# Second attention operand buffer for the packed queries and keys, with a new key scratch layout and whole-batch packing

A Trainium2 kernel in raw Bass, reviewed for correctness before it was run.

## The reference

~~~python
import numpy as np
import jax
import jax.numpy as jnp
def _softmax(x, axis=-1):
    return jax.nn.softmax(x, axis=axis)
def _gelu(x):
    return jax.nn.gelu(x, approximate=True)
def _silu(x):
    return jax.nn.silu(x)
def _sigmoid(x):
    return jax.nn.sigmoid(x)
def _layernorm(x, axis=-1, eps=1e-05):
    m = jnp.mean(x, axis=axis, keepdims=True)
    v = jnp.var(x, axis=axis, keepdims=True)
    return (x - m) / jnp.sqrt(v + eps)
def _scatter_add(tgt, idx, src, axis=0):
    return tgt.at[idx].add(src)
def _segment_sum(src, seg, n):
    return jax.ops.segment_sum(src, seg, n)
kernel_name = 'mk_prb_d1_jaxref_r8_34d001'
def setup_inputs(seed: int=0):
    np.random.seed(seed)
    _w = jnp.asarray
    def _L0_attn_setup():
        import jax, jax.numpy as jnp
        import numpy as np
        B, T, D = (1, 256, 512)
        H, G = (32, 8)
        HD = D // H
        REP = H // G
        KV_DIM = 2 * HD * G
        key = jax.random.key(seed)
        k0, k1, k2, k3 = jax.random.split(key, 4)
        x = jax.random.normal(k0, (B, T, D), dtype=jnp.float32)
        Wq = jax.random.normal(k1, (D, D), dtype=jnp.float32) * 0.02
        Wkv = jax.random.normal(k2, (D, KV_DIM), dtype=jnp.float32) * 0.02
        Wo = jax.random.normal(k3, (D, D), dtype=jnp.float32) * 0.02
        bo = jnp.zeros((D,), dtype=jnp.float32)
        return {'x': x, 'Wq': Wq, 'Wkv': Wkv, 'Wo': Wo, 'bo': bo}
    _L0_attn_in = _L0_attn_setup()
    def _L0_ffn_setup():
        import jax, jax.numpy as jnp
        import numpy as np
        H = 512
        I = 256
        E = 16
        TOPK = 4
        SI = 256
        key = jax.random.key(seed)
        ks = jax.random.split(key, 9)
        s = 0.02
        return {'hidden_states': jax.random.normal(ks[0], (2, 256, H), dtype=jnp.float32), 'gate_w': jax.random.normal(ks[1], (E, H), dtype=jnp.float32) * s, 'bias': jnp.zeros((E,), dtype=jnp.float32), 'Wg': jax.random.normal(ks[2], (E, I, H), dtype=jnp.float32) * s, 'Wu': jax.random.normal(ks[3], (E, I, H), dtype=jnp.float32) * s, 'Wd': jax.random.normal(ks[4], (E, H, I), dtype=jnp.float32) * s, 'Sg': jax.random.normal(ks[5], (SI, H), dtype=jnp.float32) * s, 'Su': jax.random.normal(ks[6], (SI, H), dtype=jnp.float32) * s, 'Sd': jax.random.normal(ks[7], (H, SI), dtype=jnp.float32) * s}
    _L0_ffn_in = _L0_ffn_setup()
    _d = {'L0_attn_x': _L0_attn_in['x'], 'L0_attn_Wq': _L0_attn_in['Wq'], 'L0_attn_Wkv': _L0_attn_in['Wkv'], 'L0_attn_Wo': _L0_attn_in['Wo'], 'L0_attn_bo': _L0_attn_in['bo'], 'L0_ffn_gate_w': _L0_ffn_in['gate_w'], 'L0_ffn_bias': _L0_ffn_in['bias'], 'L0_ffn_Wg': _L0_ffn_in['Wg'], 'L0_ffn_Wu': _L0_ffn_in['Wu'], 'L0_ffn_Wd': _L0_ffn_in['Wd'], 'L0_ffn_Sg': _L0_ffn_in['Sg'], 'L0_ffn_Su': _L0_ffn_in['Su'], 'L0_ffn_Sd': _L0_ffn_in['Sd']}
    _x0 = _d['L0_attn_x']
    _d['L0_attn_x'] = jax.random.normal(jax.random.fold_in(jax.random.key(seed), 1), (4, 256, 512), dtype=_x0.dtype)
    del _x0
    return _d
def reference(L0_attn_x, L0_attn_Wq, L0_attn_Wkv, L0_attn_Wo, L0_attn_bo, L0_ffn_gate_w, L0_ffn_bias, L0_ffn_Wg, L0_ffn_Wu, L0_ffn_Wd, L0_ffn_Sg, L0_ffn_Su, L0_ffn_Sd):
    def _L0_attn_ref(x, Wq, Wkv, Wo, bo):
        import jax, jax.numpy as jnp
        import numpy as np
        B, T, D = (1, 256, 512)
        H, G = (32, 8)
        HD = D // H
        REP = H // G
        KV_DIM = 2 * HD * G
        b, t, d = x.shape
        q = jnp.dot(x, Wq).reshape(b, t, H, HD).transpose(0, 2, 1, 3)
        kv = jnp.dot(x, Wkv).reshape(b, t, G, 2, HD).transpose(2, 3, 0, 1, 4)
        k, v = (kv[:, 0], kv[:, 1])
        k = jnp.broadcast_to(k[:, :, None], (G, b, REP, t, HD)).reshape(b, H, t, HD)
        v = jnp.broadcast_to(v[:, :, None], (G, b, REP, t, HD)).reshape(b, H, t, HD)
        scores = jnp.einsum('bhqd,bhkd->bhqk', q, k)
        causal = jnp.triu(jnp.ones((t, t), dtype=bool), 1)
        scores = jnp.where(causal[None, None], -jnp.inf, scores)
        weights = jax.nn.softmax(scores * (1.0 / HD ** 0.5), axis=-1)
        ctx = jnp.einsum('bhqk,bhkd->bhqd', weights, v)
        ctx = ctx.transpose(0, 2, 1, 3).reshape(b, t, d)
        return jnp.dot(ctx, Wo) + bo
    def _L0_ffn_ref(hidden_states, gate_w, bias, Wg, Wu, Wd, Sg, Su, Sd):
        import jax, jax.numpy as jnp
        import numpy as np
        H = 512
        I = 256
        E = 16
        TOPK = 4
        SI = 256
        orig_shape = hidden_states.shape
        x = hidden_states.reshape(-1, orig_shape[-1])
        scores = jax.nn.sigmoid(x @ gate_w.T) + bias
        topk_w, topk_idx = jax.lax.top_k(scores, TOPK)
        topk_w = topk_w / (jnp.sum(topk_w, axis=-1, keepdims=True) + 1e-20)
        cw = jnp.sum(jax.nn.one_hot(topk_idx, E, dtype=x.dtype) * topk_w[..., None], axis=1)
        g = jnp.einsum('th,eih->eti', x, Wg)
        u = jnp.einsum('th,eih->eti', x, Wu)
        z = jax.nn.silu(g) * u
        zw = z * cw.T[:, :, None]
        out = jnp.einsum('eti,ehi->th', zw, Wd)
        out = out + jax.nn.silu(x @ Sg.T) * (x @ Su.T) @ Sd.T
        return out.reshape(orig_shape)
    x = L0_attn_x
    xn = _layernorm(x, axis=-1)
    x = x + _L0_attn_ref(xn, L0_attn_Wq, L0_attn_Wkv, L0_attn_Wo, L0_attn_bo) + _L0_ffn_ref(xn, L0_ffn_gate_w, L0_ffn_bias, L0_ffn_Wg, L0_ffn_Wu, L0_ffn_Wd, L0_ffn_Sg, L0_ffn_Su, L0_ffn_Sd)
    return x
_drawn_inputs = setup_inputs
def setup_inputs(seed=0):
    import zlib
    import numpy as np
    out = dict(_drawn_inputs(seed))
    spreads = {'L0_attn_bo': (0.0, 0.1), 'L0_ffn_bias': (0.0, 0.53)}
    factors = {'L0_attn_Wq': 8.0,
     'L0_ffn_gate_w': 4.329,
     'L0_ffn_Wg': 3.313,
     'L0_ffn_Wu': 3.262,
     'L0_ffn_Wd': 3.241}
    for name, (base, spread) in spreads.items():
        noise = np.random.default_rng([zlib.crc32(name.encode()), seed]).standard_normal(out[name].shape)
        drawn = base * np.exp(spread * noise) if base else spread * noise
        out[name] = jnp.asarray(drawn.astype(out[name].dtype))
    for name, factor in factors.items():
        out[name] = (out[name] * factor).astype(out[name].dtype)
    return out
~~~

## The kernel before

This version passed the check below.

Parts that the change does not touch are left out, as marked.

~~~python
from contextlib import ExitStack
import concourse.bass as bass
from concourse import mybir
F32 = mybir.dt.float32
F32R = mybir.dt.float32r
BF16 = mybir.dt.bfloat16
F16 = mybir.dt.float16
I32 = mybir.dt.int32
ALU = mybir.AluOpType
ACT = mybir.ActivationFunctionType
AX = mybir.AxisListType
P = 128
B, T, D = 4, 256, 512
NTOK = B * T
NT = NTOK // P
KD = D // P
H, G = 32, 8
HD = D // H
REP = H // G
QT = T // P
NE, TOPK, FI = 16, 4, 256
FK = FI // P
NSLOT = (TOPK * NTOK + (NE - TOPK) + NE * (P - 1)) // P
BESIDE = ((0, 1), (2,), (3,), (4, 5), (6,), (7, 8), (9,), (10, 11))
SPS = sum(len(s) for s in BESIDE)
assert B * SPS == NSLOT + 1 and SPS % 2 == 0
NCOL = 1 + NSLOT
WCOLS = KD * 2 * FI + FK * D
GUC = KD * 2 * FI
PARTS = (slice(0, GUC), slice(GUC, WCOLS))
HALVES = (slice(0, GUC // 2), slice(GUC // 2, GUC))
STEPS = HALVES + PARTS[1:]
VG = G * HD + NE
TERMS = ((0, 0), (1, 0), (2, 0), (0, 1), (1, 1), (0, 2))
QROWS = len(TERMS) * HD
MROWS = 2
VCOL = 3 * HD + 1
QF = H * HD // P
UNITS = 2 + 2 * B
EARLY = 4
SCALE = HD ** -0.5
BIG = 1.0e30
EPS = 1e-5
class Steps:
    def __init__(self, eng, sem):
        self.eng, self.sem, self.n = eng, sem, 0
    def did(self, instruction):
        instruction.then_inc(self.sem, 1)
        self.n += 1
    def wait(self):
        self.eng.wait_ge(self.sem, self.n)
def block_program(nc, x, wqk, wvg, wo, bo, ebias, wexp, out):
    xn_rows = nc.dram_tensor("xn_rows", [NTOK + P, D], F32, kind="Internal").ap()
    q_parts = nc.dram_tensor("q_parts", [B, HD, 3, H, T], BF16, kind="Internal").ap()
    k_parts = nc.dram_tensor("k_parts", [3, G, HD, NTOK], BF16, kind="Internal").ap()
    ctx = ExitStack()
    with ctx:
        def sb(name, shape, dt):
            return ctx.enter_context(nc.sbuf_tensor(name, shape, dt))
        def sem(name):
            return ctx.enter_context(nc.semaphore(name))
        xn = sb("xn", [P, NT, D], F32)
        xT = sb("xT", [P, KD, NTOK], F32)
        wraw = sb("wraw", [P, 2, WCOLS], F32)
        wsplit = sb("wsplit", [P, 2, 2, WCOLS], F32R)
        wqk_sb = sb("wqk_sb", [P, KD, (H + G) * HD], F32)
        wo_sb = sb("wo_sb", [P, KD, D], F32)
        bo_sb = sb("bo_sb", [P, D], F32)
# ... lines 69 to 135 left out
        def as_bf16(a, cols):
            return a.bitcast(BF16)[:, 0:cols]
        at_row = as_bf16(xflat[:, 2048:4096], 4096).rearrange("p (k t n) -> p k t n", k=TOPK, t=NT)
        at_col = as_bf16(xg[:, :, :].rearrange("p a d -> p (a d)"), 1536).rearrange("p (k t n) -> p k t n", k=TOPK, t=NT)
        col_token = as_bf16(xflat[:, 256:1792], 3072).rearrange("p (k t c n) -> p k t c n", k=TOPK, t=NT, n=NCOL)
        col_gate = (wo_sb[:, 0:3, :].rearrange("p k n -> p (k n)").bitcast(BF16)
                    .rearrange("p (k t c n) -> p k t c n", k=TOPK, t=NT, n=NCOL))
        col_gate3 = (plo[:, :, :].rearrange("p a n -> p (a n)").bitcast(BF16)[:, 1152:2688]
                     .rearrange("p (k t n) -> p k t n", k=TOPK, t=NT))
        psum = ctx.enter_context(nc.psum_tensor("psum", [P, 8, 512], F32))
        def bank(i, cols=512):
            return psum[:, i, 0:cols]
        def sems(names):
            return [sem(n) for n in names.split()]
        (const_ready, sqrt_in, sqrt_done, dve_step, pool_step, xn_ready, xnT_ps, xnT_sb, exp_table, vg_ps, vg_done,
         rexp_done, mask_ready, ranks_ps, slots_known, rows_set, cols_set, tokens_set, gates_set, table_ps, tab_ready,
         v_ready) = sems(
            "const_ready sqrt_in sqrt_done dve_step pool_step xn_ready xnT_ps xnT_sb exp_table vg_ps vg_done "
            "rexp_done mask_ready ranks_ps slots_known rows_set cols_set tokens_set gates_set table_ps tab_ready v_ready")
        (xt_ps, xt_high, xt_sb, gu_ps, th_done, z_done, zt_ps, zt_high, zt_sb, dn_ps, y_sb, shared_done,
         xs_high, xs_low, ws_high, ws_low, *w_ready_high_low) = sems(
            "xt_ps xt_high xt_sb gu_ps th_done z_done zt_ps zt_high zt_sb dn_ps y_sb shared_done "
            "xs_high xs_low ws_high ws_low gu_ready down_ready gu_high down_high gu_low down_low")
        w_ready, w_high, w_low = (w_ready_high_low[i:i + 2] for i in (0, 2, 4))
        (proj_ps, hi_done, rem_done, mid_done, lo_done, ones_set, max_ps, negm_done, negm_split, nmT_ps, nmT_sb, nm_in, st_ps, exp_done, masked,
         hi16_done, lo16_done, pv_ps, csum_done, ctx_done, ct_ps, ct_sb, wo_ps, att_sb, att_out) = sems(
            "proj_ps hi_done rem_done mid_done lo_done ones_set max_ps negm_done negm_split nmT_ps nmT_sb nm_in st_ps exp_done masked "
            "hi16_done lo16_done pv_ps csum_done ctx_done ct_ps ct_sb wo_ps att_sb att_out")
        wvg_in, wqk_in, wo_in, small_in = sems("wvg_in wqk_in wo_in small_in")
        x_in = [sem(f"x_in{i}") for i in range(4)]
        we_in = [[sem(f"{part}_in{i}") for i in range(2)] for part in ("gu", "down")]
        base_in = [sem(f"base_in{i}") for i in range(2)]
        stored = [sem(f"stored{i}") for i in range(2)]
        xg_in = [sem(f"xg_in{i}") for i in range(2)]
        y_out = [sem(f"y_out{i}") for i in range(2)]
        xn_stored = [sem(f"xn_stored{i}") for i in range(2)]
        parts_out = [sem(f"parts_out{i}") for i in range(2)]
        packed = [sem(f"packed{i}") for i in range(2)]
        def arrivals(e):
            return e // 2 + 1 + e % 2
        HALF_PACK = 6 * 16
        def unit_parts(u):
            return slice(2 * (u % 2), 2 * (u % 2) + 2)
        def units_out(u):
            return 16 if u < 2 else 16 + 32 * (u // 2)
        def unit_bank(u):
            return min(u, 3)
        U1 = NT + 1
        GU, XT, DN, PV = 5, 6, 7, 4
        ZB, NM = 3, PV
        WO = (PV, 3)
        TRB = (0, 1, GU, XT)
        block = ctx.enter_context(nc.Block())
        def pack_half(eng, half, b):
            heads = slice(H // 2 * half, H // 2 * (half + 1))
            groups = slice(G // 2 * half, G // 2 * (half + 1))
            for part, (first, terms) in enumerate(((0, 3), (3, 2), (5, 1))):
                rows = slice(HD * first, HD * (first + terms))
                eng.dma_start(q_pack[rows, heads, :].rearrange("r h t -> r (h t)"),
                              q_parts[b, :, 0:terms, heads, :].rearrange("r c h t -> r c (h t)")).then_inc(packed[half], 16)
                eng.dma_start(k_pack[rows, groups, :].rearrange("r c t -> r (c t)"),
                              k_parts[part, 2 * b + half, :, :].rearrange("r (a n) -> r a n", a=1)
                              .broadcast_to([HD, terms, NTOK])).then_inc(packed[half], 16)
        def q_rows(b, f):
            return q_parts[b, :, :, P // HD * f:P // HD * (f + 1), :].rearrange("r c h t -> h r c t")
        @block.sync
        def _(sp):
            for i in range(4):
                sp.dma_start(xn[:, 2 * i:2 * i + 2, :],
                             x[2 * i * P:(2 * i + 2) * P, :].rearrange("(t p) d -> p t d", p=P)).then_inc(x_in[i], 16)
            sp.dma_start(wvg_sb[:, :, :], wvg).then_inc(wvg_in, 16)
            sp.dma_start(ebias_sb[:, :], ebias.rearrange("(a n) -> a n", a=1).broadcast_to([P, NE])).then_inc(small_in, 16)
            sp.dma_start(bo_sb[:, :], bo.rearrange("(a n) -> a n", a=1).broadcast_to([P, D])).then_inc(small_in, 16)
            sp.dma_start(wqk_sb[:, :, :], wqk).then_inc(wqk_in, 16)
            def load_base(t):
                sp.dma_start(base[:, t % 2, :], x[t * P:(t + 1) * P, :]).then_inc(base_in[t % 2], 16)
            for part, cols in enumerate(PARTS):
                sp.dma_start(wraw[:, 1, cols], wexp[NE, :, cols]).then_inc(we_in[part][1], 16)
            for t in range(NT):
                sp.wait_ge(xn_ready, t + 1)
                sp.dma_start(xn_rows[t * P:(t + 1) * P, :], xn[:, t, :]).then_inc(xn_stored[t // 4], 16)
            load_base(0)
            load_base(1)
            def store_unit(u):
                sp.wait_ge(lo_done, u + 1)
                if u < 2:
                    sp.dma_start(k_parts[:, :, :, 2 * T * u:2 * T * (u + 1)].rearrange("c g r t -> (g r) c t"),
                                 parts[:, :, unit_parts(u), :].rearrange("p c f t -> p c (f t)")).then_inc(parts_out[u % 2], 16)
                else:
                    b, half = divmod(u - 2, 2)
                    for i in range(2):
                        sp.dma_start(q_rows(b, 2 * half + i), parts[:, :, 2 * (u % 2) + i, :]).then_inc(parts_out[u % 2], 16)
            for u in range(EARLY):
                store_unit(u)
            sp.wait_ge(parts_out[1], units_out(1))
            sp.wait_ge(parts_out[0], units_out(2))
            sp.wait_ge(ones_set, 1)
            pack_half(sp, 0, 0)
            sp.wait_ge(parts_out[1], units_out(3))
            pack_half(sp, 1, 0)
            for part, cols in enumerate(PARTS):
                sp.dma_start(wraw[:, 0, cols], wexp[0, :, cols]).then_inc(we_in[part][0], 16)
            sp.wait_ge(ws_low, len(STEPS))
            for part, cols in enumerate(PARTS):
                sp.dma_start(wraw[:, 1, cols], wexp[1, :, cols]).then_inc(we_in[part][1], 16)
            for t in range(NT):
                if EARLY + t < UNITS:
# ... lines 243 to 247 left out
                if t < 2:
                    sp.wait_ge(we_in[t][0], 16)
                    sp.sem_inc(w_ready[t], 1)
            def announce(part, e):
                sp.wait_ge(we_in[part][e % 2], 16 * arrivals(e))
                sp.sem_inc(w_ready[part], 1)
            def load(part, e):
                sp.wait_ge(w_low[part], (2 - part) * (e - 1))
                sp.dma_start(wraw[:, e % 2, PARTS[part]], wexp[e, :, PARTS[part]]).then_inc(we_in[part][e % 2], 16)
            sp.wait_ge(table_ps, 2)
            sp.dma_start(wo_sb[:, :, :], wo).then_inc(wo_in, 16)
            announce(0, 1)
            for e in range(2, NE):
                load(0, e)
                if e > 2:
                    announce(1, e - 2)
                announce(0, e)
                if e > 2:
                    load(1, e - 1)
# ... lines 267 to 270 left out
        def _(pool):
# ... lines 272 to 303 left out
            pool.sem_inc(const_ready, 1)
            pool.wait_ge(small_in, 32)
            half_rows = NTOK + P // 2
            pool.dma_start(out[NTOK:half_rows, :], bo_sb[0:P // 2, :]).then_inc(y_out[0], 16)
            pool.dma_start(out[half_rows:NTOK + P, :], bo_sb[P // 2:P, :]).then_inc(y_out[1], 16)
            pool.dma_start(xn_rows[NTOK:NTOK + P, :], bo_sb[:, :]).then_inc(att_out, 16)
            def third_part(u):
                pool.wait_ge(mid_done, u + 1)
                nc.gpsimd.tensor_tensor(parts[:, 2, unit_parts(u), :].rearrange("p f t -> p (f t)"), rest[u % 2],
                                        parts[:, 1, unit_parts(u), :].rearrange("p f t -> p (f t)"),
                                        ALU.subtract).then_inc(lo_done, 1)
            for u in range(EARLY):
                third_part(u)
            for k in range(TOPK):
                if k % 2 == 0:
                    third_part(EARLY + k // 2)
                pool.wait_ge(cols_set, k + 1)
                for c in range(2):
                    nc.gpsimd.tensor_tensor(col_token[:, k, :, c], at_col[:, k],
                                            token_b[:, c, :].rearrange("p (t a) -> p t a", a=1).broadcast_to([P, NT, NCOL]),
                                            ALU.mult).then_inc(tokens_set, 1)
            for k in range(TOPK):
                if k == 2:
                    third_part(EARLY + 2)
                for c in range(3):
                    nc.gpsimd.tensor_tensor(col_gate3[:, k] if c == 2 else col_gate[:, k, :, c], at_col[:, k],
                                            gate3[:, c, :, k:k + 1].broadcast_to([P, NT, NCOL]), ALU.mult).then_inc(gates_set, 1)
            for u in range(EARLY + 3, UNITS):
                third_part(u)
            pool.wait_ge(att_out, 16)
            pool.wait_ge(gates_set, 3 * TOPK)
            pool.wait_ge(tab_ready, 1)
            for each in xn_stored:
                pool.wait_ge(each, 8 * NT)
            def rows_of(s):
                return bass.IndirectOffsetOnAxis(ap=tab[:, s + 1, 0:1].bitcast(I32), axis=0)
            def gather(s, par, free):
                if free is not None:
                    pool.wait_ge(xt_ps, free)
                nc.gpsimd.indirect_dma_start(out=xg[:, par, :], out_offset=None, in_=xn_rows,
                                             in_offset=rows_of(s)).then_inc(xg_in[par], 16)
            def causal(b, g):
                pool.wait_ge(exp_done, G * b + g + 2)
                first = pexp[:, g % 2, 0:1024].rearrange("p (r q) -> p r q", r=REP)[:, :, 0:P]
                second = pexp[:, g % 2, 1024:1536].rearrange("p (r q) -> p r q", r=REP)
                for block_ in (first, second):
                    nc.gpsimd.affine_select(out=block_, in_=block_, compare_op=ALU.is_ge, fill=0.0, base=0,
                                            pattern=[[0, REP], [1, P]], channel_multiplier=-1).then_inc(masked, 1)
            def add_rows(b, j):
                s, par = SPS * b + (j - 1), 1 - j % 2
                pool.wait_ge(y_sb, s + 3)
                pool.wait_ge(y_out[1 - par], 8 * SPS * b + 16 * ((j + 1) // 2 + 1))
                if j == 0:
                    pool.wait_ge(att_out, 16 * b + 16)
                nc.gpsimd.indirect_dma_start(out=out, out_offset=rows_of(s), in_=ysb[:, par, :], in_offset=None,
                                             compute_op=ALU.add).then_inc(y_out[par], 16)
            def down_low(place, number):
                pool.wait_ge(w_high[1], number)
                nc.gpsimd.tensor_tensor(wsplit[:, place, 1, PARTS[1]], wraw[:, place, PARTS[1]],
                                        wsplit[:, place, 0, PARTS[1]].bitcast(F32), ALU.subtract).then_inc(w_low[1], 1)
# ... lines 364 to 369 left out
            def add_attention(b):
                pool.wait_ge(att_sb, QT * b + (QT + 1))
                pool.wait_ge(y_out[0], 8 * SPS * b + (8 * SPS + 16))
                pool.dma_start(out[T * b:T * (b + 1), :].rearrange("(t p) d -> p t d", p=P), att[:, :, :],
                               accum_op=ALU.add).then_inc(att_out, 16)
            def sequence(b, last):
                for g in range(G):
                    causal(b, g)
                    for j in BESIDE[g]:
                        if not (last and j + 3 >= SPS - 1):
                            gather(SPS * b + (j + 3), 1 - j % 2, SPS * b + (j + 2))
                        s = SPS * b + j
                        if 0 < s < NSLOT:
                            down_low_of(first_in(s))
                        add_rows(b, j)
                add_attention(b)
            gather(0, 0, None)
            gather(1, 1, None)
            gather(2, 0, 1)
            down_low(0, 1)
            pool.wait_ge(att_out, 16)
            for each in stored:
                pool.wait_ge(each, 8 * NT)
            for b in range(B):
                sequence(b, b == B - 1)
            pool.wait_ge(att_out, 16 * B + 16)
        @block.scalar
        def _(act):
            S = nc.scalar.activation
# ... lines 399 to 404 left out
            def xs_high_part(n):
                act.wait_ge(xnT_sb, n + 1)
                S(xgT[:, n % 2, 0, :, :], xT[:, :, n * P:(n + 1) * P], ACT.Copy).then_inc(xs_high, 1)
            def ws_high_part(i):
                act.wait_ge(we_in[i // 2][1], 16)
# ... lines 410 to 424 left out
            act.wait_ge(exp_table, 1)
            S(rt[:, 0, :, :], vg_sb[:, :, G * HD:VG], ACT.Exp, scale=-1.0).then_inc(rexp_done, 1)
            def high_part(u):
                act.wait_ge(proj_ps, u + 1)
                if u >= 2:
                    act.wait_ge(parts_out[u % 2], units_out(u - 2))
                S(parts[:, 0, unit_parts(u), :], bank(unit_bank(u)).rearrange("p (f t) -> p f t", f=2),
                  ACT.Copy).then_inc(hi_done, 1)
# ... lines 433 to 441 left out
            def tanh(n, par):
                act.wait_ge(gu_ps, n + 1 - (n >= U1) if isinstance(n, int) else n)
                if not isinstance(n, int) or n >= 2:
                    act.wait_ge(z_done, n - 1)
# ... lines 446 to 450 left out
            def x_high(s, par):
                act.wait_ge(xt_ps, s + 1)
                S(xgT[:, par, 0, :, :], bank(XT).rearrange("p (k n) -> p k n", k=KD), ACT.Copy).then_inc(xt_high, 1)
            def weights_high(place, number, cols, part):
                act.wait_ge(w_ready[part], number)
                S(wsplit[:, place, 0, cols], wraw[:, place, cols], ACT.Copy).then_inc(w_high[part], 1)
            def first_in(s):
                return act.value_load(where[0:1, 2, s + 1:s + 2], min_val=0, max_val=NE)
# ... lines 459 to 473 left out
            for n in range(NT):
# ... lines 475 to 478 left out
                tanh(n, n % 2)
                if EARLY + n < UNITS:
                    middle_part(EARLY + n)
                if n + 2 < NT:
                    xs_high_part(n + 2)
            z_high(NT - 1, 1, XT)
            def minus_maxima(idx, half):
                act.wait_ge(nmT_ps, idx + 1)
                S(negmT[:, :], psum[0:MROWS * QT * H // 2, NM if idx else 3, 0:P], ACT.Copy).then_inc(nmT_sb, 1)
                act.wait_ge(nmT_sb, idx + 1)
                act.dma_start(q_pack[QROWS:QROWS + MROWS, H // 2 * half:H // 2 * (half + 1), :]
                              .rearrange("p h (q c) -> p (h q) c", q=QT),
                              negmT[:, :]).then_inc(nm_in, 16)
            minus_maxima(0, 0)
            for i, cols in enumerate(STEPS):
                if i == 2:
                    act.wait_ge(dn_ps, NT)
                weights_high(0, 1, cols, i // 2)
            x_high(0, 0)
            act.wait_ge(slots_known, 1)
# ... lines 499 to 502 left out
            for i in range(2):
                act.wait_ge(parts_out[i], units_out(UNITS - 2 + i))
            def numerators(b, g):
                act.wait_ge(st_ps, G * b + g + 1)
# ... lines 507 to 511 left out
                act.wait_ge(pv_ps, G * b + g + 1)
                S(phi[:, g % 2, :], pexp[:, g % 2, :], ACT.Copy).then_inc(hi16_done, 1)
            def context_evac(b):
                for qt in range(QT):
                    act.wait_ge(ct_ps, QT * b + qt + 1)
                    S(ctxT[:, qt, :, :], bank(qt).rearrange("p (k n) -> p k n", k=KD), ACT.Copy).then_inc(ct_sb, 1)
            def sequence(b, last, ahead):
                for g in range(G):
                    numerators(b, g)
                    if g % 4 == 3 and not last:
                        pack_half(act, g // 4, b + 1)
                    for j in BESIDE[g]:
                        s, par = SPS * b + j, j % 2
                        here, number = ahead
                        z_high(s + (U1 - 1), 1 - par)
                        if s + 1 < NSLOT:
                            x_high(s + 1, 1 - par)
                            gate_up_high(number)
                        if j == BESIDE[g][-1] and (g == 3 or g == 7 and not last):
                            minus_maxima(2 * b + (g // 4 + 1), 1 - g // 4)
                        if s < NSLOT:
                            tanh(s + U1, par)
                        ahead = number, first_in(s + 2) if s + 2 < NSLOT else None
                        if j == BESIDE[g][0]:
                            high16(b, g)
                        if 0 < s < NSLOT:
                            down_high(here)
                        y_evac(b, j)
                context_evac(b)
                return ahead
            ahead = None, first_in(1)
            for b in range(B):
                ahead = sequence(b, b == B - 1, ahead)
        @block.vector
        def _(dve):
            own = Steps(dve, dve_step)
            V = nc.vector
            def op(ins):
# ... lines 550 to 573 left out
            def xs_low_part(n):
                dve.wait_ge(xs_high, n + 1)
                V.tensor_tensor(xgT[:, n % 2, 1, :, :], xT[:, :, n * P:(n + 1) * P],
                                xgT[:, n % 2, 0, :, :].bitcast(F32), ALU.subtract).then_inc(xs_low, 1)
            def ws_low_part(i):
                dve.wait_ge(ws_high, i + 1)
                V.tensor_tensor(wsplit[:, 0, 1, STEPS[i]], wraw[:, 1, STEPS[i]], wsplit[:, 0, 0, STEPS[i]].bitcast(F32),
                                ALU.subtract).then_inc(ws_low, 1)
            def remainder(u):
                dve.wait_ge(hi_done, u + 1)
                if u >= 2:
                    dve.wait_ge(lo_done, u - 1)
                V.tensor_tensor(rest[u % 2].rearrange("p (f t) -> p f t", f=2),
                                bank(unit_bank(u)).rearrange("p (f t) -> p f t", f=2),
                                parts[:, 0, unit_parts(u), :], ALU.subtract).then_inc(rem_done, 1)
            V.memset(negm[:, :, :, :, :], 0.0).then_inc(ones_set, 1)
            xs_low_part(0)
# ... lines 591 to 665 left out
            def columns(k):
# ... lines 667 to 669 left out
                V.tensor_tensor(at_row[:, k], lane[:, :].rearrange("p (a n) -> p a n", a=1).broadcast_to([P, NT, P]),
                                row_col[:, 0, :, k:k + 1].broadcast_to([P, NT, P]), ALU.is_equal).then_inc(rows_set, 1)
            def slot_tokens():
                dve.wait_ge(table_ps, 1)
# ... lines 674 to 678 left out
            def slot_gates():
                dve.wait_ge(table_ps, 2)
                op(V.tensor_copy(tab_f[:, 1, :], psum[:, PV, 2 * NCOL:3 * NCOL]))
                op(V.tensor_tensor(tab_f[:, 2, :], tab_f[:, 1, :], psum[:, PV, 3 * NCOL:4 * NCOL], ALU.add))
                V.tensor_tensor(tab[:, :, 1], tab_f[:, 2, :], psum[:, PV, 4 * NCOL:5 * NCOL], ALU.add).then_inc(tab_ready, 1)
            def slot_experts():
                by_slot = [P, NCOL, NE]
# ... lines 686 to 704 left out
            def gated(n, par):
                dve.wait_ge(th_done, n + 1 - (n >= U1) if isinstance(n, int) else n)
                if not isinstance(n, int) or n:
                    dve.wait_ge(z_done, n)
# ... lines 709 to 725 left out
            def maxima(m, g):
                for qt in range(QT):
                    dve.wait_ge(max_ps, QT * m + qt + 1)
                    s_ = (psum[:, 1:3, :] if qt else psum[:, 0:1, :]).rearrange("p a (r n) -> p (a r) n", n=(qt + 1) * P)
                    V.tensor_reduce(negm[:, g // 4, 0, REP * (g % 4):REP * (g % 4) + REP, qt], s_, AX.X, ALU.max,
# ... lines 731 to 767 left out
            def x_low(s, par):
                dve.wait_ge(xt_high, s + 1)
                V.tensor_tensor(xgT[:, par, 1, :, :], bank(XT).rearrange("p (k n) -> p k n", k=KD),
                                xgT[:, par, 0, :, :].bitcast(F32), ALU.subtract).then_inc(xt_sb, 1)
            def gu_low(place, number, half):
                dve.wait_ge(w_high[0], 2 * number + half)
                V.tensor_tensor(wsplit[:, place, 1, HALVES[half]], wraw[:, place, HALVES[half]],
                                wsplit[:, place, 0, HALVES[half]].bitcast(F32), ALU.subtract).then_inc(w_low[0], 1)
            def first_in(s):
                return dve.value_load(where[0:1, 2, s + 1:s + 2], min_val=0, max_val=NE)
# ... lines 778 to 799 left out
            def attention_out(b):
                for qt in range(QT):
                    dve.wait_ge(wo_ps, QT * b + qt + 1)
                    if qt == 0:
                        dve.wait_ge(att_out, 16 * b + 16)
                    V.tensor_tensor(att[:, qt, :], bank(WO[qt]), bo_sb[:, :], ALU.add).then_inc(att_sb, 1)
            def sequence(b, last, number):
                for g in range(G):
# ... lines 808 to 834 left out
        def _(pe):
            MM, TR = nc.tensor.matmul, nc.tensor.transpose
# ... lines 837 to 856 left out
            def project(u):
# ... lines 858 to 862 left out
                else:
                    b, half = divmod(u - 2, 2)
                    for i in range(2):
                        f = 2 * half + i
                        for k in range(KD):
                            last = MM(psum[:, dst, i * T:(i + 1) * T], wqk_sb[:, k, f * P:(f + 1) * P],
                                      xT[:, k, T * b:T * (b + 1)], start=k == 0, stop=k == KD - 1, skip_group_check=True)
                last.then_inc(proj_ps, 1)
            pe.wait_ge(wqk_in, 16)
            for u in range(EARLY):
# ... lines 873 to 886 left out
            last.then_inc(ranks_ps, 1)
            def split_weights(place, part, c):
                if isinstance(place, int):
                    return wsplit[:, place, part, c:c + 512]
# ... lines 891 to 900 left out
            def z_transpose(n, par, to=ZB):
                pe.wait_ge(z_done, n + 1)
                for k in range(FK):
                    last = TR(psum[:, to, k * P:(k + 1) * P], zz[:, par, k * P:(k + 1) * P], ident[:, :])
                last.then_inc(zt_ps, 1)
            def down(n, par, place):
                pe.wait_ge(zt_sb, n + 1)
                split_product(bank(DN), lambda a, k: zT[:, par, a, k, :], place, GUC, FK).then_inc(dn_ps, 1)
            def scores_for_max(b, m, g):
                for qt in range(QT):
                    keys = (qt + 1) * P
                    for r in range(REP):
                        MM(psum[:, qt * (1 + r // 2), (r % (REP // (qt + 1))) * keys:(r % (REP // (qt + 1)) + 1) * keys],
                           q_pack[0:QROWS, REP * g + r, qt * P:(qt + 1) * P], k_pack[0:QROWS, g, 0:keys],
                           start=r % (REP // (qt + 1)) == 0, stop=False, skip_group_check=True)
                    for half in range(qt + 1):
                        heads = REP // (qt + 1)
                        last = MM(psum[:, qt + half, :].rearrange("p (r n) -> p r n", r=heads)[:, :, qt * P:(qt + 1) * P],
                                  ident_b[:, :], mask_b[:, :].rearrange("p (a n) -> p a n", a=1).broadcast_to([P, heads, P]),
                                  start=False, stop=True, skip_group_check=True)
                    last.then_inc(max_ps, 1)
            def maxima_transpose(steps, half, to=NM):
                pe.wait_ge(negm_split, steps // 4)
                TR(psum[0:MROWS * QT * H // 2, to, 0:P], negm[:, half].rearrange("p c h q -> p (c h q)"),
                   ident[:, :]).then_inc(nmT_ps, 1)
            pe.wait_ge(ws_low, 2)
            for n in range(NT):
                if EARLY + n < UNITS:
                    pe.wait_ge(rem_done, EARLY + n)
                    project(EARLY + n)
                if n:
                    z_transpose(n - 1, (n - 1) % 2, XT)
                pe.wait_ge(xs_low, n + 1)
                gate_up(n % 2, 0)
                if n % 2:
                    if n == 1:
                        pe.wait_ge(packed[0], HALF_PACK)
                    else:
                        pe.wait_ge(negm_done, 2 * (n // 2))
                    scores_for_max(0, n // 2, n // 2)
                if n == 3:
                    pe.wait_ge(rows_set, TOPK)
                    pe.wait_ge(tokens_set, 2 * TOPK)
                    for m in range(NT * TOPK):
                        last = MM(psum[:, PV, 0:2 * NCOL], at_row[:, m // NT, m % NT, :],
                                  col_token[:, m // NT, m % NT].rearrange("p c n -> p (c n)"), start=m == 0,
                                  stop=m == NT * TOPK - 1, skip_group_check=True)
# ... lines 948 to 958 left out
                if n:
# ... lines 960 to 962 left out
                    down(n - 1, (n - 1) % 2, 0)
            pe.wait_ge(rem_done, UNITS)
            maxima_transpose(4, 0, 3)
            z_transpose(NT - 1, 1, XT)
            pe.wait_ge(shared_done, NT - 1)
            down(NT - 1, 1, 0)
            def scores(b, g, max_steps):
                h0 = REP * g
                pe.wait_ge(exp_done, G * b + g + 1)
                pe.wait_ge(negm_done, 2 * max_steps)
                if g % 4 == 0:
                    pe.wait_ge(nm_in, 16 * (2 * b + g // 4 + 1))
                if g == 0:
                    pe.wait_ge(att_sb, QT * b + 1)
                rows = slice(0, QROWS + MROWS)
                for pr in range(2):
                    MM(psum[:, pr, :], k_pack[rows, g, 0:P], q_pack[rows, h0 + 2 * pr:h0 + 2 * pr + 2, :],
                       start=True, stop=True)
                MM(psum[:, 2, :], k_pack[rows, g, P:T], q_pack[rows, h0:h0 + REP, P:T],
                   start=True, stop=True).then_inc(st_ps, 1)
            def weighted(b, g):
                i = G * b + g
                pe.wait_ge(lo16_done, i + 3)
                pe.wait_ge(csum_done, i + 1)
                for qt in range(QT):
                    for r in range(REP):
                        c = (qt * REP + r) * VCOL
                        parts = [(p_, kt) for kt in range(qt + 1) for p_ in (phi, plo)]
                        for m, (p_, kt) in enumerate(parts):
                            col = r * T + qt * P if kt == 0 else 2 * 512 + r * P
                            last = MM(psum[:, PV, c:c + VCOL], p_[:, g % 2, col:col + P],
                                      v_pack[:, QT * (g % B) + kt, 2 * b + g // B, 0:VCOL],
                                      start=m == 0, stop=m == len(parts) - 1, skip_group_check=True)
                last.then_inc(pv_ps, 1)
            def output_projection(b, nm_count):
# ... lines 998 to 1006 left out
                for qt in range(QT):
                    pe.wait_ge(ct_sb, QT * b + qt + 1)
                    for k in range(KD):
                        last = MM(bank(WO[qt]), ctxT[:, qt, k, :], wo_sb[:, k, :], start=k == 0, stop=k == KD - 1)
# ... lines 1011 to 1022 left out
            def sequence(b, last, before):
# ... lines 1024 to 1029 left out
                for g in range(G):
                    scores(b, g, G * b + (min(g + 4, G) if last else g + 4))
                    for j in BESIDE[g]:
# ... lines 1033 to 1038 left out
                        if not (last and j + 1 >= SPS - 1):
                            rows_transpose(s + 1, 1 - j % 2, 8 * SPS * b + 16 * ((j + 1) // 2 + 1))
                        if j == BESIDE[g][-1] and (g == 3 or g == 7 and not last):
                            pe.wait_ge(csum_done, G * b + g + 1)
                            maxima_transpose(G * b + (g + 5), 1 - g // 4)
                        if real:
                            pe.wait_ge(w_low[0], 2 * number)
                            pe.wait_ge(xt_sb, s + 1)
                            gate_up(j % 2, place)
                            if j < SPS - (2 if last else 1):
                                ahead = expert_of(s + 1)
                        if first and not (last and g >= 4):
                            pe.wait_ge(exp_done, G * b + g + 2)
                            half = 1 - g // 4
                            if g % 4 == 0:
                                pe.wait_ge(packed[half], HALF_PACK * (b + 2 - half))
                            scores_for_max(b, G * b + (g + 4), (g + 4) % G)
                        pe.wait_ge(w_low[1], prev[1])
                        pe.wait_ge(y_sb, s + 1)
                        down(s + (U1 - 1), 1 - j % 2, prev[0])
                        if first:
                            if g:
                                weighted(b, g - 1)
                        elif g == G - 1:
                            if not last:
                                pe.wait_ge(nmT_sb, 2 * b + 3)
                            weighted(b, g)
# ... lines 1066 to 1072 left out
def kernel(**inputs):
# ... lines 1074 to 1098 left out
    args = [nc.dram_tensor(name, v.shape, mybir.dt.from_np(v.dtype), kind="ExternalInput").ap() for name, v in laid.items()]
    out = nc.dram_tensor("out", (NTOK + P, D), F32, kind="ExternalOutput").ap()
# ... lines 1101 to 1104 left out
~~~

## The change

The packed query and key operands for attention get a second buffer, so that one batch's packs can be loaded while the previous batch is still being multiplied. The second pair lives in `xT` and the front of `wqk_sb`, which are no longer needed once the projections and the shared expert have read them. The `k_parts` scratch is laid out row first, so that one copy brings both key groups of a batch. SP packs batch 1 and ScalarE packs batches 2 and 3, spread over the steps of the preceding batch, with `packed_next` and `ones_next` telling TensorE when they are ready.

~~~diff
--- before.py
+++ after.py
@@ -51,9 +51,9 @@
         self.eng.wait_ge(self.sem, self.n)
 def block_program(nc, x, wqk, wvg, wo, bo, ebias, wexp, out):
     xn_rows = nc.dram_tensor("xn_rows", [NTOK + P, D], F32, kind="Internal").ap()
     q_parts = nc.dram_tensor("q_parts", [B, HD, 3, H, T], BF16, kind="Internal").ap()
-    k_parts = nc.dram_tensor("k_parts", [3, G, HD, NTOK], BF16, kind="Internal").ap()
+    k_parts = nc.dram_tensor("k_parts", [HD, 3, G, NTOK], BF16, kind="Internal").ap()
     ctx = ExitStack()
     with ctx:
         def sb(name, shape, dt):
             return ctx.enter_context(nc.sbuf_tensor(name, shape, dt))
@@ -141,8 +141,11 @@
         col_gate = (wo_sb[:, 0:3, :].rearrange("p k n -> p (k n)").bitcast(BF16)
                     .rearrange("p (k t c n) -> p k t c n", k=TOPK, t=NT, n=NCOL))
         col_gate3 = (plo[:, :, :].rearrange("p a n -> p (a n)").bitcast(BF16)[:, 1152:2688]
                      .rearrange("p (k t n) -> p k t n", k=TOPK, t=NT))
+        q_packs = (q_pack[:, :, :], xT[:, :, :].rearrange("p k n -> p (k n)").bitcast(BF16).rearrange("p (h t) -> p h t", h=H))
+        k_packs = (k_pack[:, :, :], wqk_sb[:, :, :].rearrange("p k n -> p (k n)")[:, 0:G * T // 2].bitcast(BF16)
+                   .rearrange("p (g t) -> p g t", g=G))
         psum = ctx.enter_context(nc.psum_tensor("psum", [P, 8, 512], F32))
         def bank(i, cols=512):
             return psum[:, i, 0:cols]
         def sems(names):
@@ -170,15 +173,16 @@
         y_out = [sem(f"y_out{i}") for i in range(2)]
         xn_stored = [sem(f"xn_stored{i}") for i in range(2)]
         parts_out = [sem(f"parts_out{i}") for i in range(2)]
         packed = [sem(f"packed{i}") for i in range(2)]
+        packed_next, ones_next = sem("packed_next"), sem("ones_next")
         def arrivals(e):
             return e // 2 + 1 + e % 2
-        HALF_PACK = 6 * 16
+        PACK = 6 * 16
         def unit_parts(u):
             return slice(2 * (u % 2), 2 * (u % 2) + 2)
         def units_out(u):
-            return 16 if u < 2 else 16 + 32 * (u // 2)
+            return 32 + 32 * (u // 2)
         def unit_bank(u):
             return min(u, 3)
         U1 = NT + 1
         GU, XT, DN, PV = 5, 6, 7, 4
@@ -193,10 +197,20 @@
                 rows = slice(HD * first, HD * (first + terms))
                 eng.dma_start(q_pack[rows, heads, :].rearrange("r h t -> r (h t)"),
                               q_parts[b, :, 0:terms, heads, :].rearrange("r c h t -> r c (h t)")).then_inc(packed[half], 16)
                 eng.dma_start(k_pack[rows, groups, :].rearrange("r c t -> r (c t)"),
-                              k_parts[part, 2 * b + half, :, :].rearrange("r (a n) -> r a n", a=1)
+                              k_parts[:, part, 2 * b + half, :].rearrange("r (a n) -> r a n", a=1)
                               .broadcast_to([HD, terms, NTOK])).then_inc(packed[half], 16)
+        def pack_one(eng, i, b):
+            part, first, terms = ((0, 0, 3), (1, 3, 2), (2, 5, 1))[i // 2]
+            rows = slice(HD * first, HD * (first + terms))
+            if i % 2 == 0:
+                eng.dma_start(q_packs[b % 2][rows].rearrange("r h t -> r (h t)"),
+                              q_parts[b, :, 0:terms, :, :].rearrange("r c h t -> r c (h t)")).then_inc(packed_next, 16)
+            else:
+                eng.dma_start(k_packs[b % 2][rows].rearrange("r c t -> r (c t)"),
+                              k_parts[:, part, 2 * b:2 * b + 2, :].rearrange("r (c a) n -> r c (a n)", c=1)
+                              .broadcast_to([HD, terms, 2 * NTOK])).then_inc(packed_next, 16)
         def q_rows(b, f):
             return q_parts[b, :, :, P // HD * f:P // HD * (f + 1), :].rearrange("r c h t -> h r c t")
         @block.sync
         def _(sp):
@@ -218,10 +232,11 @@
             load_base(1)
             def store_unit(u):
                 sp.wait_ge(lo_done, u + 1)
                 if u < 2:
-                    sp.dma_start(k_parts[:, :, :, 2 * T * u:2 * T * (u + 1)].rearrange("c g r t -> (g r) c t"),
-                                 parts[:, :, unit_parts(u), :].rearrange("p c f t -> p c (f t)")).then_inc(parts_out[u % 2], 16)
+                    for i in range(2):
+                        sp.dma_start(k_parts[:, :, :, T * (2 * u + i):T * (2 * u + i + 1)].rearrange("r c g t -> g r c t"),
+                                     parts[:, :, 2 * u + i, :]).then_inc(parts_out[u % 2], 16)
                 else:
                     b, half = divmod(u - 2, 2)
                     for i in range(2):
                         sp.dma_start(q_rows(b, 2 * half + i), parts[:, :, 2 * (u % 2) + i, :]).then_inc(parts_out[u % 2], 16)
@@ -253,8 +268,14 @@
                 sp.sem_inc(w_ready[part], 1)
             def load(part, e):
                 sp.wait_ge(w_low[part], (2 - part) * (e - 1))
                 sp.dma_start(wraw[:, e % 2, PARTS[part]], wexp[e, :, PARTS[part]]).then_inc(we_in[part][e % 2], 16)
+            for i in range(2):
+                sp.wait_ge(parts_out[i], units_out(UNITS - 2 + i))
+            sp.wait_ge(proj_ps, UNITS)
+            sp.wait_ge(xs_low, NT)
+            for i in range(6):
+                pack_one(sp, i, 1)
             sp.wait_ge(table_ps, 2)
             sp.dma_start(wo_sb[:, :, :], wo).then_inc(wo_in, 16)
             announce(0, 1)
             for e in range(2, NE):
@@ -382,11 +403,15 @@
                         if 0 < s < NSLOT:
                             down_low_of(first_in(s))
                         add_rows(b, j)
                 add_attention(b)
+            pool.wait_ge(proj_ps, UNITS)
+            pool.wait_ge(lo_done, UNITS)
+            nc.gpsimd.memset(k_packs[1][QROWS:P], 1.0).then_inc(ones_next, 1)
             gather(0, 0, None)
             gather(1, 1, None)
             gather(2, 0, 1)
+            pool.wait_ge(ones_next, 1)
             down_low(0, 1)
             pool.wait_ge(att_out, 16)
             for each in stored:
                 pool.wait_ge(each, 8 * NT)
@@ -485,9 +510,9 @@
             def minus_maxima(idx, half):
                 act.wait_ge(nmT_ps, idx + 1)
                 S(negmT[:, :], psum[0:MROWS * QT * H // 2, NM if idx else 3, 0:P], ACT.Copy).then_inc(nmT_sb, 1)
                 act.wait_ge(nmT_sb, idx + 1)
-                act.dma_start(q_pack[QROWS:QROWS + MROWS, H // 2 * half:H // 2 * (half + 1), :]
+                act.dma_start(q_packs[idx // 2 % 2][QROWS:QROWS + MROWS, H // 2 * half:H // 2 * (half + 1), :]
                               .rearrange("p h (q c) -> p (h q) c", q=QT),
                               negmT[:, :]).then_inc(nm_in, 16)
             minus_maxima(0, 0)
             for i, cols in enumerate(STEPS):
@@ -517,10 +542,8 @@
                     S(ctxT[:, qt, :, :], bank(qt).rearrange("p (k n) -> p k n", k=KD), ACT.Copy).then_inc(ct_sb, 1)
             def sequence(b, last, ahead):
                 for g in range(G):
                     numerators(b, g)
-                    if g % 4 == 3 and not last:
-                        pack_half(act, g // 4, b + 1)
                     for j in BESIDE[g]:
                         s, par = SPS * b + j, j % 2
                         here, number = ahead
                         z_high(s + (U1 - 1), 1 - par)
@@ -536,8 +559,10 @@
                             high16(b, g)
                         if 0 < s < NSLOT:
                             down_high(here)
                         y_evac(b, j)
+                        if 0 < b < B - 1 and j < 6:
+                            pack_one(act, j, b + 1)
                 context_evac(b)
                 return ahead
             ahead = None, first_in(1)
             for b in range(B):
@@ -910,9 +935,9 @@
                 for qt in range(QT):
                     keys = (qt + 1) * P
                     for r in range(REP):
                         MM(psum[:, qt * (1 + r // 2), (r % (REP // (qt + 1))) * keys:(r % (REP // (qt + 1)) + 1) * keys],
-                           q_pack[0:QROWS, REP * g + r, qt * P:(qt + 1) * P], k_pack[0:QROWS, g, 0:keys],
+                           q_packs[m // G % 2][0:QROWS, REP * g + r, qt * P:(qt + 1) * P], k_packs[m // G % 2][0:QROWS, g, 0:keys],
                            start=r % (REP // (qt + 1)) == 0, stop=False, skip_group_check=True)
                     for half in range(qt + 1):
                         heads = REP // (qt + 1)
                         last = MM(psum[:, qt + half, :].rearrange("p (r n) -> p r n", r=heads)[:, :, qt * P:(qt + 1) * P],
@@ -933,9 +958,9 @@
                 pe.wait_ge(xs_low, n + 1)
                 gate_up(n % 2, 0)
                 if n % 2:
                     if n == 1:
-                        pe.wait_ge(packed[0], HALF_PACK)
+                        pe.wait_ge(packed[0], PACK)
                     else:
                         pe.wait_ge(negm_done, 2 * (n // 2))
                     scores_for_max(0, n // 2, n // 2)
                 if n == 3:
@@ -975,11 +1000,11 @@
                 if g == 0:
                     pe.wait_ge(att_sb, QT * b + 1)
                 rows = slice(0, QROWS + MROWS)
                 for pr in range(2):
-                    MM(psum[:, pr, :], k_pack[rows, g, 0:P], q_pack[rows, h0 + 2 * pr:h0 + 2 * pr + 2, :],
+                    MM(psum[:, pr, :], k_packs[b % 2][rows, g, 0:P], q_packs[b % 2][rows, h0 + 2 * pr:h0 + 2 * pr + 2, :],
                        start=True, stop=True)
-                MM(psum[:, 2, :], k_pack[rows, g, P:T], q_pack[rows, h0:h0 + REP, P:T],
+                MM(psum[:, 2, :], k_packs[b % 2][rows, g, P:T], q_packs[b % 2][rows, h0:h0 + REP, P:T],
                    start=True, stop=True).then_inc(st_ps, 1)
             def weighted(b, g):
                 i = G * b + g
                 pe.wait_ge(lo16_done, i + 3)
@@ -1048,11 +1073,14 @@
                             if j < SPS - (2 if last else 1):
                                 ahead = expert_of(s + 1)
                         if first and not (last and g >= 4):
                             pe.wait_ge(exp_done, G * b + g + 2)
-                            half = 1 - g // 4
-                            if g % 4 == 0:
-                                pe.wait_ge(packed[half], HALF_PACK * (b + 2 - half))
+                            if b == 0 and g == 0:
+                                pe.wait_ge(packed[1], PACK)
+                            if g == 4:
+                                pe.wait_ge(packed_next, PACK * (b + 1))
+                            if b == 0 and g == 4:
+                                pe.wait_ge(ones_next, 1)
                             scores_for_max(b, G * b + (g + 4), (g + 4) % G)
                         pe.wait_ge(w_low[1], prev[1])
                         pe.wait_ge(y_sb, s + 1)
                         down(s + (U1 - 1), 1 - j % 2, prev[0])
~~~

## The check

The check is the build for the chip, then a run in the instruction-level simulator with its race detector on. The run must end, and the outputs must be finite and agree with the reference within bounds. The ways it can end:

A. it passes
B. a data race: two accesses to the same memory (SBUF, PSUM or DRAM) that nothing orders, a PSUM bank conflict among them
C. a semaphore race: a wait that different increments can meet, or an increment or clear that is not ordered with a wait and can change what the wait sees
D. deadlock or hang: instructions wait on each other for ever, whether the build finds the cycle, the simulator stops, or the run times out
E. NaN or inf turns up in an output or on the way
F. wrong values: finite, but they differ from the reference by more than the check allows
G. a read of memory that was never written or still holds another tile's data, or an access out of bounds
H. the build refuses the kernel: no space, an operand or instruction that the hardware rules do not allow, or a check of the builder such as low-precision accumulation
I. the chip stops the program with an error

## The review, before the run

**Reuse of `xT` and `wqk_sb` (highest risk).** SP overwrites partitions 0–95 of `xT` and of the first 1024 words of `wqk_sb`.
- The visible readers of `xT` are `project`, `xs_high_part` and `xs_low_part`. `sp.wait_ge(proj_ps, UNITS)` covers the projections. `sp.wait_ge(xs_low, NT)` covers both split halves, because `xs_low_part` first waits for `xs_high`.
- Sizes fit. `xT` holds 4·1024 words, which is 8192 bf16 = H·T. The key view takes 2048 bf16 out of the 2560 words of `wqk_sb`.
- The Pool memset of rows 96–127 waits for `proj_ps` at `UNITS`. It touches no partition that the pack DMAs write.
- The least trusted point is the omitted list of tiles. If a view used in the main loop already sat in `xT` or `wqk_sb`, this would corrupt it. `xflat` fits `xn` rather than `xT`: its two parts match the two `xn_stored` halves, and `at_row` is filled while `xT` is still being split.

**Overwriting a pack that is in use.** In sequence b (1 or 2), ScalarE writes `q_packs[(b + 1) % 2]`.
- That buffer's last reader is `scores(b-1, 7)`. ScalarE issues the first pack after `numerators(b, 0)`, which waits for `st_ps` at G·b+1, and TensorE reaches that count only after `scores(b-1, 7)`.
- `scores_for_max` for batch b reads the other buffer.
- The earlier fill of the same buffer was waited for by TensorE before those scores, so the two writes are ordered too.

**The maxima rows.** `idx // 2 % 2` gives 0,0,1,1,0,0,1,1 for idx 0–7. Idx 2b+1 is batch b, half 1, and idx 2b+2 is batch b+1, half 0, so each lands in its own batch's buffer. `scores` still waits for `nm_in` before each half. Rows 96–97 of the second key pack are ones, and TensorE waits for `ones_next` at b=0, g=4, before the first `scores(1, 0)`.

**`packed_next` counts.** SP adds 6·16 = 96 for batch 1. ScalarE adds 96 in b=1 (j = 0–5) and 96 in b=2. TensorE waits for 96, 192 and 288 at g=4 of b=0, 1 and 2. Each later group starts only after TensorE has passed the earlier wait, so no increment of another batch can satisfy one. `packed[0]` is waited for at n=1 and `packed[1]` at b=0, g=0, each with six DMAs.

**`parts_out` counts.** Every unit now issues two DMAs, so `units_out` = 32 + 32·(u//2). The totals are 160 and 160, which match the waits for units 8 and 9. Units 1 and 3 share a semaphore, but `high_part(3)` waits for unit 1's 32 before unit 3 can be produced and stored. The wait for `units_out(1)` is therefore unambiguous.

**Layout.** `k_parts[:, :, :, T·(2u+i) : …]` rearranged to `g r c t` matches partition p = 16g + r and `parts[:, :, 2u+i, :]`, in the same form as `q_rows`. In `pack_one`, `2b:2b+2` flattened is 2048 contiguous elements and lands at key group 4a + n//256, which is what two `pack_half` copies produced. Row order r·terms + c agrees for q and k.

**Deadlock.** SP's new waits follow its loop over the shared tiles and need only earlier work by the other engines. Pool's waits need the projections and its own third parts, which come earlier in its program. ScalarE's last pack for a batch follows `y_evac(b, 5)`, which depends on TensorE's step 5. TensorE first waits for it at step 6, so there is no cycle.

**Uninitialised reads, build, numerics.** `scores` reads rows 0–97: 96 packed, two of maxima or ones, all written. The memset starts at partition 96 with 32 partitions. The bitcast-and-rearrange form is already used by `col_gate`. PSUM use and arithmetic are unchanged. Two more semaphores stay under the 256 on the core, of which some are reserved.

Chances: A 0.82, B 0.07, C 0.02, D 0.03, E 0.01, F 0.03, G 0.01, H 0.01, I 0.00.

Forecast: A

## The result

The version passed the check. It also gave the right result on a Trainium2 chip.

## An earlier try

An earlier version of this change failed with a data race:

~~~text
RaceCondition: Serialization hazard (Pool instruction with Q7 core 6 writing SBUF partitions 96-111 then Pool instruction with Q7 core 0 writing SBUF partitions 96-111): the earlier instruction is Pool instruction #56 and engine Pool is only synchronized with Pool instructions through #54 when the current instruction issues; two Q7 cores both reading, or both writing, the same 16 SBUF partitions at the same time can corrupt data and hang the Pool engine (seen on trn2 hardware). Make the Pool engine wait for the earlier instruction's completion before it issues the current one.
Earlier instruction:
I-365 :  PL TensorTensor wait:S[mid_done]>=10 out=[dt.bfloat16@stage_set+2560:[[4096, 128], [1, 512]]] in=[dt.float32@plo_set:[[1536, 128], [1, 512]], dt.bfloat16@stage_set+1536:[[4096, 128], [1, 512]]] op=AluOpType.subtract  update:S[lo_done]++1
Current instruction:
I-372 :  PL Memset wait:S[proj_ps]>=10 out=[dt.bfloat16@wqk_sb_set+491520:[[5120, 32], [1, 2048]]] mode=Const constant=16256  update:S[ones_next]++1
~~~

From that version to this one:

~~~diff
--- before.py
+++ after.py
@@ -399,22 +399,24 @@
                     for j in BESIDE[g]:
                         if not (last and j + 3 >= SPS - 1):
                             gather(SPS * b + (j + 3), 1 - j % 2, SPS * b + (j + 2))
                         s = SPS * b + j
                         if 0 < s < NSLOT:
                             down_low_of(first_in(s))
                         add_rows(b, j)
                 add_attention(b)
             pool.wait_ge(proj_ps, UNITS)
+            pool.wait_ge(lo_done, UNITS)
             nc.gpsimd.memset(k_packs[1][QROWS:P], 1.0).then_inc(ones_next, 1)
             gather(0, 0, None)
             gather(1, 1, None)
             gather(2, 0, 1)
+            pool.wait_ge(ones_next, 1)
             down_low(0, 1)
             pool.wait_ge(att_out, 16)
             for each in stored:
                 pool.wait_ge(each, 8 * NT)
             for b in range(B):
                 sequence(b, b == B - 1)
             pool.wait_ge(att_out, 16 * B + 16)
         @block.scalar
         def _(act):
~~~

## Which parts matter

Each of these was run through the same check:

- the change without its part at lines 222 to 386 (from `sp.dma_start(k_parts[:, :, :, 2 * T * u:2 * T * (u + 1)].rearrange("c `) of the kernel before: deadlocked ("DeadlockException: Deadlock detected! / simulate(): machine quiescent with 54 timeline(s) still parked — deadlock: /   core 0 I-11180: parked on DeviceAcquire { device: Engine { engine: PE, component: WAIT_STAGE }, role: OTHER, parts: DeviceParts { mask: 65535, mode: 0 } }")

## Why

**Pool after Pool.** This place decided the outcome of the earlier try. `third_part(u)` waits for `mid_done` at u + 1, so the reported TensorTensor with `wait:S[mid_done]>=10` is u = 9, the last of UNITS = 2 + 2·4 = 10. Its output covers 128 partitions.

The memset's output offset 491520, with 5120 elements per partition, is partition 96, and it spans 32 partitions. The tool says core 6 wrote partitions 96–111 in the first instruction and core 0 wrote them in the second. The two write different tensors, so no bytes overlap; the hazard is two Q7 cores on the same 16 partitions.

The earlier try had only `pool.wait_ge(proj_ps, UNITS)`, which is a TensorE count and says nothing of this third part's completion. `pool.wait_ge(lo_done, UNITS)` is met only when all ten visible increments from `third_part` have arrived.

The mirror case comes after the memset: `down_low(0, 1)` is a full-height Pool instruction, and `pool.wait_ge(ones_next, 1)` stands before it. Omitting that wait alone was not run.

**Counts on `parts_out`.** Every unit now issues two DMAs, so five even and five odd units bring each semaphore to 5·32 = 160 = `units_out(8)` = `units_out(9)`.

The run without lines 222 to 386 keeps one DMA for units 0 and 1 but the new `units_out`. In code order, SP's `store_unit(0)` then brings `parts_out[0]` to 16. SP's `store_unit(2)` would add more, but it waits for `lo_done` at 3. ScalarE's `high_part(2)` waits for `units_out(0)` = 32, and unit 2's later parts follow from it. So ScalarE waits for SP, and SP waits for ScalarE's work.

That removal also drops SP's packs and the memset, so TensorE's waits for `packed_next` and `ones_next` would fail as well. The message names a PE timeline but no semaphore, so it does not say which wait stopped the machine first.

**Reuse of `xT` and `wqk_sb`.** SP packs batch 1 only after `sp.wait_ge(proj_ps, UNITS)` and `sp.wait_ge(xs_low, NT)`, which cover the visible readers. The race detector found no other view in conflict. Dropping either wait was not run.

**Overwriting a pack.** ScalarE's packs for batch b + 1 (b = 1, 2) come after `numerators(b, 0)`, which waits for `st_ps` at G·b + 1. TensorE's queue reaches that only after the last scores of batch b − 1, the previous user of that buffer. The DRAM sources are ready because ScalarE has already waited for `units_out(UNITS - 2 + i)`.

**`packed_next` and the step bound.** The totals are 96, 192 and 288 against `PACK * (b + 1)`. BESIDE[4] is (6,), so TensorE waits in step 6, before that step's `down`. ScalarE's six packs end at j = 5. A pack left to j = 6 would follow `y_evac(b, 6)`. The body of `y_evac` is left out; if it waits for step 6's product, as the counts on `y_sb` suggest, TensorE has not yet issued that product and the two would lock. That slip was not run.

**Indices.** `idx // 2 % 2` sends maxima 0,1 to buffer 0, 2,3 to buffer 1, and so on, in step with `b % 2` in `scores` and `m // G % 2` in `scores_for_max`. An error here could give wrong values or a race on a pack in use; it was not run.

The evidence does not show which of the three places inside the removed part is needed alone, nor whether each new wait is the weakest that suffices.

## On a chip

The chip run gave the right result, so the numbers are confirmed there, but one right run does not show that every order of events is safe. For the Pool hazard, the tool message says such an overlap can corrupt data and hang the Pool engine and was seen on trn2 hardware. How the earlier try behaves on a chip is not run.

## The review in hindsight

The forecast was right. The deciding steps were the counts on `parts_out` and `packed_next` and the order "TensorE reaches that count only after `scores(b-1, 7)`". The removed-part run deadlocked, which fits the review's point that the DMA count per unit and `units_out` must agree.

There is one real flaw. The review closed the memset with "The Pool memset of rows 96–127 waits for `proj_ps` at `UNITS`. It touches no partition that the pack DMAs write." That compares it with TensorE and with DMAs, but not with the Pool instructions on either side of it. `lo_done` appears only as "its own third parts" under deadlock, and the Pool wait on `ones_next` is not explained at all. By that argument the earlier try, which lacked both waits, would have been passed too.

Two things in the code pointed there. A Pool engine that waits for its own increments is a sign that its queue order was not enough. The memset starts at partition 96, while `third_part` and `down_low` cover all partitions. The review checked those partitions against the pack DMAs and as a build matter, but not against the other Pool instructions.

## What to carry to other kernels

The earlier try raced because Q7 core 0 and Q7 core 6 wrote the same 16 partitions with no completion wait between the two instructions. The Trainium skill's GPSIMD page says consecutive Pool instructions are no barrier between the cores, but its fixed map of core to partitions would not have foretold core 0 at partition 96, so do not rely on that map for an offset start. When the number of DMAs per unit changes, recount every threshold on that semaphore together with the issuing code.
